# A change to a kernel

A Trainium2 kernel in raw Bass. Each change is traced through the code before it is run; then its result is given, and at the end why.

## The inputs

From the reference program:

~~~python
kernel_name = 'mk_gnn_preln_d4_gnn_r32_91e867'
~~~

The reference program's inputs, by name, type and shape:

~~~text
x: float32 [3125, 96]
src: int32 [100000]
dst: int32 [100000]
edge_attr_32: float32 [100000, 32]
edge_attr_96: float32 [100000, 96]
L1_gnn_W1: float32 [96, 96]
L1_gnn_b1: float32 [96]
L1_gnn_W2: float32 [96, 96]
L1_gnn_b2: float32 [96]
L1_gnn_W3: float32 [96, 96]
L1_gnn_b3: float32 [96]
L2_gnn_W1: float32 [96, 96]
L2_gnn_b1: float32 [96]
L2_gnn_W2: float32 [96, 96]
L2_gnn_b2: float32 [96]
L3_gnn_mW1: float32 [128, 96]
L3_gnn_mb1: float32 [96]
L3_gnn_mW2: float32 [96, 96]
L3_gnn_mb2: float32 [96]
L3_gnn_gW1: float32 [128, 96]
L3_gnn_gb1: float32 [96]
L3_gnn_gW2: float32 [96, 1]
L3_gnn_gb2: float32 [1]
L3_gnn_uW1: float32 [192, 96]
L3_gnn_ub1: float32 [96]
L3_gnn_uW2: float32 [96, 96]
L3_gnn_ub2: float32 [96]
L3_gnn_ln_g: float32 [96]
L3_gnn_ln_b: float32 [96]
~~~

## The kernel

This version passes the check below. Parts that the changes do not touch are left out, as marked.

~~~python
import concourse.bass as bass
from concourse import mybir
from contextlib import ExitStack
N = 3125
D = 96
DE = 32
E = 100000
NP = 125
# ... lines 9 to 14 stand in the diff
NPAIR = ET // 2
CW = N + 3
BANK = 512
HOPS = 10
ALPHA = 0.1
BETA = 0.9
THETA = BETA ** HOPS + ALPHA * sum(BETA ** i for i in range(HOPS))
LIFT = 64.0
EPS = 1e-5
LOADS = 23
FAR = 8192.0
SPAN = 64
RING = 7
LAG = 2
PICKED = 5
FIRST_HALF = 16
EDGES = 4
ON = 2
BY = GT - ON
# ... lines 34 to 37 left out
SLOTS = 3
STEPS = 8191
WIN = 20
NW = -(-N // WIN)
WB = 4
WG = 12
ROUND = 12582912.0
WROW = 28
# ... lines 46 to 51 left out
I32 = mybir.dt.int32
# ... lines 53 to 57 left out
def within(nc, value, most):
    return nc.s_assert_within(value, 0, most, skip_runtime_bounds_check_because=
                              "the tables that the bounds are read from hold it in this range for any edges")
class Chain:
    def __init__(self, engine, sem):
        self.engine, self.sem, self.count = engine, sem, 0
    def __call__(self, instruction):
        self.count += 1
        instruction.then_inc(self.sem, 1)
        self.engine.wait_ge(self.sem, self.count)
# ... lines 68 to 89 left out
class Memory:
    def __init__(self, nc, ctx, stage):
        self.nc, self.ctx, self.stage = nc, ctx, stage
    def sb(self, name, shape, dt):
        return self.ctx.enter_context(self.nc.sbuf_tensor(f"{self.stage}_{name}", shape, dt))
    def ps(self, name, shape, dt):
        return self.ctx.enter_context(self.nc.psum_tensor(f"{self.stage}_{name}", shape, dt))
    def sem(self, name):
        return self.ctx.enter_context(self.nc.semaphore(f"{self.stage}_{name}"))
def count_edges(nc, g, x, src, dst, dst_groups):
    with ExitStack() as ctx:
# ... lines 101 to 111 left out
        wins = work[0:1, 0:2 * (NW // WG + 1) * WROW].bitcast(I32)
        ones = m.sb("ones", [NP, 1], F16)
        low = g["counts"][:, :].bitcast(F32)
        dst_i = low[:, 6000:6000 + ET].bitcast(I32)
# ... lines 116 to 120 left out
        groups_i = low[:NG, 0:1024].bitcast(I32)
# ... lines 122 to 125 left out
        before = low[:, 2600:2728]
# ... lines 127 to 141 left out
        loaded = m.sem("loaded"); made = m.sem("made"); chain = m.sem("chain")
# ... lines 143 to 151 left out
        def slot_parts(of, at):
            slot = within(nc, of.snap(at), BANK)
            return slot, [hot[i][:, bass.ds(slot, WIN * NT)] for i in range(2)], near[:, bass.ds(slot, 256)]
        def windows(of, i, n=WG, lows=False):
            row = wins[0:1, bass.ds(i * WROW, n + 1 + n if lows else n + 1)]
            _, got = nc.values_load_multi_w_load_instructions(
                row, engines=[of], min_val=0, max_val=NW * NPAIR,
                skip_runtime_bounds_check_because="the table is made on the chip from the numbers of pairs")
            return [v & PAIRS for v in got[0:n + 1]], got[n + 1:]
        @block.sync
        def _(sp):
# ... lines 163 to 167 left out
        def _(pool):
            nc.gpsimd.iota(first, [[WIN, NW]], base=0, channel_multiplier=0,
                           allow_small_or_imprecise_dtypes=True).then_inc(made, 1)
            nc.gpsimd.iota(last, [[WIN, NW]], base=WIN - 1, channel_multiplier=0,
                           allow_small_or_imprecise_dtypes=True).then_inc(made, 1)
            nc.gpsimd.iota(tile_no, [[1, GT]], base=0, channel_multiplier=GT,
                           allow_small_or_imprecise_dtypes=True).then_inc(made, 1)
# ... lines 175 to 178 left out
            nc.gpsimd.memset(zeros, 0.0).then_inc(made, 1)
            pool.wait_ge(placed, 4)
            nc.gpsimd.affine_select(out=ident[:, :], in_=ident[:, :], compare_op=ALU.not_equal, fill=1.0,
                                    base=0, pattern=[[-1, 128]], channel_multiplier=1).then_inc(made, 1)
            nc.gpsimd.affine_select(out=before, in_=before, compare_op=ALU.is_gt, fill=0.0,
                                    base=0, pattern=[[1, 128]], channel_multiplier=-1).then_inc(made, 1)
            nc.gpsimd.affine_select(out=starts, in_=starts, compare_op=ALU.is_gt, fill=0.0,
                                    base=0, pattern=[[1, NW + 1]], channel_multiplier=-1).then_inc(made, 1)
            nc.gpsimd.affine_select(out=starts_far, in_=starts_far, compare_op=ALU.is_gt, fill=0.0,
                                    base=-128, pattern=[[1, NW + 1]], channel_multiplier=-1).then_inc(made, 1)
            nc.gpsimd.iota(start_at[:, :], [[-WIN * NT, NW + 2]], base=0, channel_multiplier=0,
                           allow_small_or_imprecise_dtypes=True).then_inc(made, 1)
            nc.gpsimd.iota(iota, [[1, WIN * NT]], base=0, channel_multiplier=0,
                           allow_small_or_imprecise_dtypes=True).then_inc(made, 1)
            nc.gpsimd.iota(pairs2, [[1, 128], [0, 2]], base=0, channel_multiplier=0,
                           allow_small_or_imprecise_dtypes=True).then_inc(made, 1)
        @block.scalar
        def _(act):
# ... lines 197 to 199 left out
            def empty(w, b, wide, end, j=None):
                act.wait_ge(used, end + 2)
                if j is not None:
                    shift_keys(w + 2, j)
                to = g["counts"][0:NP, :].rearrange("p (h w) -> p h w", w=CW)[:, :, bass.ds(w * WIN, wide)]
                got = sums[0:NP, b, 0:WIN * NT].rearrange("p (t h) -> p h t", h=NT)[:, :, 0:wide]
                nc.scalar.activation(to, got, ACT.Copy).then_inc(emptied[b], 1)
# ... lines 207 to 209 left out
            with act.Fori(0, NW // WG) as i:
                bounds, _ = windows(mybir.EngineType.Activation, i)
                for j in range(WG):
                    empty(i * WG + j, j % WB, WIN, bounds[j + 1], j)
            bounds, _ = windows(mybir.EngineType.Activation, NW // WG, NW % WG)
            for j in range(NW % WG):
                w = NW - NW % WG + j
                empty(w, j % WB, min(WIN, N - w * WIN), bounds[j + 1])
# ... lines 218 to 220 left out
        def _(dve):
            link = Chain(dve, chain)
            dve.wait_ge(loaded, 64)
            dve.wait_ge(made, 11)
# ... lines 225 to 236 left out
            numbers = tile_no.unsqueeze(1).to_broadcast(wide)
            link(nc.vector.tensor_tensor(in_hi, in_hi, numbers, ALU.mult))
            link(nc.vector.tensor_scalar(tile_no, tile_no, -(FAR + 1.0), None, ALU.add))
            link(nc.vector.tensor_tensor(in_lo, in_lo, numbers, ALU.mult))
# ... lines 241 to 245 left out
            link(nc.vector.tensor_scalar(strides, strides, 1.0 / SPAN, 0.5 / SPAN - 0.5, ALU.mult, ALU.add))
# ... lines 247 to 263 left out
                link(nc.vector.tensor_reduce(row[:, 0:1], wins_ps[0:n, 256 * a:256 * a + NG], AX, ALU.min))
                link(nc.vector.tensor_reduce(row[:, 1:2], wins_ps[0:n, 256 * a + 128:256 * a + 128 + NG], AX, ALU.max))
                link(nc.vector.tensor_scalar(row[:, 1:2], row[:, 1:2], 1.0, None, ALU.max))
                link(nc.vector.tensor_scalar(row[:, 0:1], row[:, 0:1], FAR, None, ALU.add))
                link(nc.vector.tensor_scalar(row[:, 2:3], row[:, 1:2], -1.0, None, ALU.add))
                link(nc.vector.tensor_tensor(row[:, 0:1], row[:, 0:1], row[:, 2:3], ALU.min))
                link(nc.vector.tensor_tensor(row[:, 1:2], row[:, 1:2], row[:, 0:1], ALU.subtract))
                link(nc.vector.tensor_scalar(row[:, 1:2], row[:, 1:2], 0.5, 0.25, ALU.mult, ALU.add))
                link(nc.vector.tensor_scalar(row[:, 1:2], row[:, 1:2], ROUND, -ROUND, ALU.add, ALU.add))
            dve.sem_inc(spans, 1)
            dve.wait_ge(rows, 1)
            table = wins[:, :].rearrange("a (w k) -> a w k", k=WROW)
            whole, left = NW // WG, NW % WG
            got = wins_ps[0:1, 0:NW + 1]
            low_of = wins_ps[0:1, 160:160 + NW]
            for k in range(WG + 1):
                nc.vector.tensor_copy(table[:, 0:whole, k:k + 1],
                                      got[:, k:k + 1 + WG * (whole - 1)][:, ::WG].unsqueeze(2))
            nc.vector.tensor_copy(table[:, 0:whole, WG + 1:2 * WG + 1],
# ... lines 283 to 289 stand in the diff
            link(nc.vector.tensor_copy(steps[:, :, 2:3], steps_ps[0:1, 128:128 + NG].unsqueeze(2)))
            nc.vector.memset(g["counts"][:, :].rearrange("p (t w) -> p t w", w=CW)[:, :, N:CW], 0.0).then_inc(tables, 1)
            dve.wait_ge(tables, 1)
            at, tile, upto, turn = (dve.alloc_register(k) for k in ("at", "tile", "upto", "turn"))
            dve.reg_mov(at, 0)
            dve.reg_mov(turn, 1)
            def compare(w, j, begin, end, lo):
                nth = dve.snap(w + 1)
                dve.reg_mov(tile, lo)
                dve.reg_mov(upto, end)
                dve.wait_ge(shifted, nth)
                dve.sem_inc(begun, 1)
                with dve.Fori(begin, upto):
                    dve.wait_ge(used, turn)
                    slot, hots, nears = slot_parts(dve, at)
                    now = within(nc, dve.snap(tile), ET - 1)
                    low = src_n[:, bass.ds(now, 2)].unsqueeze(1).to_broadcast([EP, 128, 2])
                    nc.vector.tensor_tensor(nears.rearrange("p (c i) -> p c i", i=2), pairs2, low, ALU.is_equal)
# ... lines 308 to 315 left out
            with dve.Fori(0, NW // WG) as i:
                bounds, lows = windows(mybir.EngineType.DVE, i, lows=True)
                for j in range(WG):
                    compare(i * WG + j, j, bounds[j], bounds[j + 1], lows[j])
            bounds, lows = windows(mybir.EngineType.DVE, NW // WG, NW % WG, lows=True)
# ... lines 321 to 328 left out
        def _(pe):
# ... lines 330 to 332 left out
            pe.wait_ge(made, 11)
            pe.wait_ge(parts, 1)
            for a, (w0, n) in enumerate(part_w):
                nc.tensor.transpose(wins_ps[0:n, 256 * a:256 * a + NG], lo_part[:, w0:w0 + n], ident[0:NG, 0:NG])
                end = nc.tensor.transpose(wins_ps[0:n, 256 * a + 128:256 * a + 128 + NG], hi_part[:, w0:w0 + n],
                                          ident[0:NG, 0:NG])
            end.then_inc(turned, 1)
            pe.wait_ge(spans, 1)
            def row(to, column, matrix, start=True, stop=True):
                return nc.tensor.matmul(to, column, matrix, start=start, stop=stop)
# ... lines 343 to 353 left out
            def gather(nth, b, begin, end):
                pe.reg_mov(upto, end)
# ... lines 356 to 358 left out
                with pe.Fori(begin, upto):
# ... lines 360 to 368 left out
            with pe.Fori(0, NW // WG) as i:
                bounds, _ = windows(mybir.EngineType.PE, i)
                for j in range(WG):
                    gather(i * (WG // WB) + (j // WB + 1), j % WB, bounds[j], bounds[j + 1])
            bounds, _ = windows(mybir.EngineType.PE, NW // WG, NW % WG)
# ... lines 374 to 377 left out
            for m0 in range(NT):
                for k in range(NT):
                    at = k * CW + m0 * NP
                    end = nc.tensor.matmul(table_ps[:, m0:m0 + 1], g["counts"][0:NP, at:at + 128], ones[:, :],
                                           start=(k == 0), stop=(k == NT - 1))
            end.then_inc(degrees, 1)
def power_iterations(nc, g):
    with ExitStack() as ctx:
# ... lines 386 to 404 left out
        def _(act):
# ... lines 406 to 408 left out
            def highs(seen, to):
                for q, (m0, n) in enumerate(GROUPS):
                    act.wait_ge(value, seen + (q + 1))
                    nc.scalar.activation(half[to][:, m0:m0 + n, 0:D], t[:, m0:m0 + n, :],
# ... lines 413 to 423 left out
        def _(dve):
# ... lines 425 to 454 left out
            def hop(done, to):
                for q, (m0, n) in enumerate(GROUPS):
                    g0 = 4 * ((q + to + 1) % 2)
# ... lines 458 to 466 left out
                    nc.vector.tensor_tensor(half[to][:, m0:m0 + n, D:2 * D], v, half[to][:, m0:m0 + n, 0:D],
# ... lines 468 to 473 left out
            for q, (m0, n) in enumerate(GROUPS):
                g0 = 4 * ((q + 1) % 2)
                v, to = t[:, m0:m0 + n, :], x[:, m0:m0 + n, :]
# ... lines 477 to 481 left out
                link(nc.vector.tensor_tensor(to, to, v, ALU.add))
                normalize_relu(nc, link, root_asked, root_done, dve, to, h[:, m0:m0 + n, :], v,
                               s[:, :, m0:m0 + n], q + 3)
        @block.tensor
        def _(pe):
# ... lines 487 to 509 left out
def transpose_counts(nc, g, stage):
    with ExitStack() as ctx:
# ... lines 512 to 516 left out
        full = m.sem("full"); near_out = m.sem("near_out"); far_out = m.sem("far_out"); made = m.sem("made")
# ... lines 518 to 521 left out
        def _(dve):
            nc.vector.tensor_copy(ident[:, :], g["ident"][0:NP, 0:NP]).then_inc(made, 1)
            for c, (a, b, n) in enumerate(chunks):
                dve.wait_ge(full, c + 1)
                got = near[0:NP, c % 4, 0:512].rearrange("p (n w) -> p n w", w=128)[:, 0:n, 0:NP]
                if a is None:
                    for i in range(n):
                        last = nc.vector.tensor_copy(counts[:, b + i, (b + i) * NP:(b + i + 1) * NP], got[:, i, :])
                else:
                    last = nc.vector.tensor_copy(counts[:, b:b + n, a * NP:(a + 1) * NP], got)
                last.then_inc(near_out, 1)
        @block.scalar
        def _(act):
            for c, (a, b, n) in enumerate(chunks):
                if a is not None:
                    act.wait_ge(full, c + 1)
                    got = far[0:NP, c % 4, 0:512].rearrange("p (n w) -> p n w", w=128)[:, 0:n, 0:NP]
                    to = counts[:, a, b * NP:(b + n) * NP].rearrange("p (n w) -> p n w", w=NP)
                    nc.scalar.activation(to, got, ACT.Copy).then_inc(far_out, 1)
        @block.tensor
        def _(pe):
            pe.wait_ge(made, 1)
            for c, (a, b, n) in enumerate(chunks):
                if c >= 4:
                    pe.wait_ge(near_out, c - 3)
                    pe.wait_ge(far_out, c - 3 if chunks[c - 4][0] is not None else far_chunks)
                if a is not None:
                    far_chunks = c + 1
                for i in range(n):
                    at = 128 * i
                    if a is None:
# ... lines 553 to 560 left out
def convolutions(nc, g, weights, biases):
    with ExitStack() as ctx:
# ... lines 563 to 578 left out
        def _(sp):
# ... lines 580 to 587 left out
        def _(act):
# ... lines 589 to 609 left out
        def _(dve):
# ... lines 611 to 614 left out
            for c in range(3):
                for q, (m0, n) in enumerate(GROUPS):
                    k = c * ngr + q
                    dve.wait_ge(mixed, k + 1)
                    got = sums[0:NP, 2 + q % 2, 0:n * 128].rearrange("p (n w) -> p n w", w=128)[:, :, 0:D]
                    nc.vector.tensor_tensor(t[:, m0:m0 + n, :], got, spread(dinv[:, m0:m0 + n], D),
# ... lines 621 to 628 left out
                for q, (m0, n) in enumerate(GROUPS):
# ... lines 630 to 640 left out
                    else:
                        to = x[:, m0:m0 + n, :]
                        link(nc.vector.tensor_tensor(to, to, v, ALU.add))
                        normalize_relu(nc, link, root_asked, root_done, dve, to, v, t[:, m0:m0 + n, :],
# ... lines 645 to 647 left out
        def _(pe):
            for c in range(3):
# ... lines 650 to 668 left out
                    for i in range(n):
                        last = nc.tensor.transpose(sums[0:D, q % 2, i * 128:i * 128 + NP], h[:, m0 + i, :],
                                                   g["ident"][0:NP, 0:NP])
                    last.then_inc(turned, 1)
                    if q >= 1:
                        mix(q - 1)
                mix(ngr - 1)
                for q, (m0, n) in enumerate(GROUPS):
                    k = c * ngr + q
                    if q >= 2:
                        pe.wait_ge(drained, k - 1)
                    if q == 0:
                        pe.wait_ge(value, (c + 1) * ngr)
                    for i in range(n):
                        for j in range(NT):
                            if q == 0 and i == 0 and j % 4 == 0:
                                pe.wait_ge(split, c * ngr + j // 4 + 1)
                            at = j * CW + (m0 + i) * NP
# ... lines 687 to 697 stand in the diff
    return groups // 2 * PICKED + groups % 2 * 2
class GateInputs:
    def __init__(self, nc, ctx, weights):
        m = Memory(nc, ctx, "pre")
        mw1, mb1, mw2, mb2, gw1, gb1, gw2, gb2, uw1, ub1, uw2, ub2, ln_g, ln_b = weights
        self.mw1, self.gw1 = mw1, gw1
        self.iota = m.sb("iota", [EP, N + SPAN], F32)
        self.dst_f = m.sb("dst_f", [EP, ET], F32)
        self.aggT = m.sb("aggT", [D + 1, N + SPAN], F32)
        space = m.sb("space", [EP, NT * PICKED * EP], F32)
        self.pick = space[0:NP, :].bitcast(F16).rearrange("p (s t e) -> p s t e", s=2, t=NT)
        self.hT = space[0:D, 0:N]
        self.first = space[0:NP, 3136:3136 + 2 * 4 * 2 * D].rearrange("p (i n d) -> p i n d", i=2, n=4)
        self.gated = space[:, 4736:4736 + 2 * GT * D].rearrange("p (i k d) -> p i k d", i=2, k=GT)
        self.t = space[0:NP, 6272:6272 + NT * D].rearrange("p (t d) -> p t d", d=D)
        self.gate_pick = space[0:NP, 8704:8704 + NT * ON * EP].bitcast(F16).rearrange("p (t e) -> p t e", t=NT)
        self.parts = m.sb("parts", [NP, NT, 2 * D], F16)
        self.middle = m.sb("middle", [NP, 1], F32)
        self.node_no = m.sb("node_no", [NP, NT], F32)
        self.w1 = m.sb("w1", [D + DE, 2 * D], F32)
        self.wh = m.sb("wh", [D, 2 * D], F32)
        self.we = m.sb("we", [3 * DE, 2 * D], F32)
        self.b1 = m.sb("b1", [NP, 2 * D], F32)
        self.gw2 = m.sb("gw2", [EP, D], F32)
        self.gb2 = m.sb("gb2", [EP, 1], F32)
        self.mw2 = m.sb("mw2", [D + 1, D], F32)
        self.uh = m.sb("uh", [D, D], F32)
        self.ua = m.sb("ua", [D, D], F32)
        self.ub1 = m.sb("ub1", [D, 1], F32)
        self.uw2 = m.sb("uw2", [D, D], F32)
        self.ub2 = m.sb("ub2", [NP, D], F32)
        self.scale = m.sb("scale", [NP, D], F32)
        self.shift = m.sb("shift", [NP, D], F32)
        self.loaded = m.sem("loaded"); self.agg_cleared = m.sem("agg_cleared")
        self.first_out = m.sem("first_out"); self.first_stored = [m.sem(f"first_stored{i}") for i in range(2)]
        self.table = nc.dram_tensor("first_rows", [N, 2 * D], F32, kind="Internal").ap()
        row = lambda v, n: v.unsqueeze(0).to_broadcast([n, v.shape[0]])
        self.loads = [(self.wh[:, 0:D], mw1[0:D, :]), (self.wh[:, D:2 * D], gw1[0:D, :]),
                      (self.w1[:, 0:D], mw1), (self.w1[:, D:2 * D], gw1),
                      (self.b1[:, 0:D], row(mb1, NP)), (self.b1[:, D:2 * D], row(gb1, NP)),
                      (self.gw2[:, :], row(gw2.rearrange("d a -> (d a)"), EP)), (self.gb2[:, :], row(gb2, EP)),
                      (self.mw2[0:D, :], mw2), (self.mw2[D:D + 1, :], row(mb2, 1)),
                      (self.uh[:, :], uw1[0:D, :]), (self.ua[:, :], uw1[D:2 * D, :]),
                      (self.ub1[:, :], ub1.unsqueeze(1)), (self.uw2[:, :], uw2), (self.ub2[:, :], row(ub2, NP)),
                      (self.scale[:, :], row(ln_g, NP)), (self.shift[:, :], row(ln_b, NP))]
def message_layer(nc, g, src_rows, dst, edges, w1, b1, w2, b2, pre):
    with ExitStack() as ctx:
        m = Memory(nc, ctx, "msg")
        x, h, s = g["x"], g["h"], g["s"]
        table, src_i = g["h_rows"], g["src_i"]
# ... lines 748 to 751 left out
        onehot = m.sb("onehot", [EP, LAG, GT, SPAN], F32)
        src_row = m.sb("src_row", [NP, 2, PICKED * EP], I32)
        src_near = m.sb("src_near", [NP, 2, PICKED * EP], F16)
        aggT = m.sb("aggT", [D, N + SPAN], F32)
# ... lines 756 to 762 left out
        dst_i = both[:, 0:ET].bitcast(I32)
        sums = m.ps("sums", [128, 8, BANK], F32)
        total = [sums[0:D, b, 0:SPAN] for b in range(LAG)]
        got = [sums[:, 2, :].rearrange("p (i w) -> p i w", w=256),
               sums[:, 3:5, :].rearrange("p b (i w) -> p (b i) w", w=256)]
        loaded = m.sem("loaded"); made = m.sem("made"); chain = m.sem("chain")
# ... lines 769 to 783 left out
        def _(sp):
# ... lines 785 to 796 left out
            for group in range(NG):
# ... lines 798 to 806 left out
                if group == RING - 1:
                    for to, frm in pre.loads:
                        sp.dma_start(to, frm).then_inc(pre.loaded, 16)
# ... lines 810 to 814 left out
            tiles = pre.table.rearrange("(t p) d -> p t d", p=NP)
# ... lines 816 to 819 left out
        def _(pool):
            nc.gpsimd.memset(middle[:, :], -MIDDLE).then_inc(numbered, 1)
            nc.gpsimd.iota(node_no[:, :], [[NP, NT]], base=-int(MIDDLE), channel_multiplier=1,
                           allow_small_or_imprecise_dtypes=True).then_inc(numbered, 1)
            nc.gpsimd.iota(iota[:, :], [[1, N + SPAN]], base=0, channel_multiplier=0,
                           allow_small_or_imprecise_dtypes=True).then_inc(made, 1)
            nc.gpsimd.memset(aggT[:, N:N + SPAN], 0.0).then_inc(made, 1)
            pool.wait_ge(g["h_stored"], 16 * len(GROUPS))
            for group in range(NG):
# ... lines 829 to 831 left out
                for k in range(GT - len(picked_tiles(group))):
                    at = group * GT + k
                    nc.gpsimd.indirect_dma_start(
                        out=rows[:, r, k, :], out_offset=None, in_=table,
# ... lines 836 to 839 left out
        def _(act):
# ... lines 841 to 892 left out
        def _(dve):
# ... lines 894 to 908 left out
            dve.wait_ge(made, 2)
# ... lines 910 to 912 left out
            def add_edges(group):
                r, n = group % RING, len(picked_tiles(group))
                k = GT - n
                halves, of_edges = got[group % 2][:, 0:n, :], edge[:, group % EDGES, :, :]
                dve.wait_ge(edge_ready[group % EDGES], 16 * (group // EDGES + 1))
                dve.wait_ge(gathered, tiles_picked(group + 1))
                nc.vector.tensor_tensor(rows[:, r, k:GT, :], halves[:, :, 0:D], of_edges[:, k:GT, :],
                                        ALU.add).then_inc(half_placed, 1)
                by_dma = sum(GT - len(picked_tiles(i)) for i in range(r, group + 1, RING))
                dve.wait_ge(rows_ready[r], 16 * by_dma)
                nc.vector.tensor_tensor(rows[:, r, 0:k, :], rows[:, r, 0:k, :], of_edges[:, 0:k, :],
                                        ALU.add).then_inc(added, 1)
                dve.wait_ge(half_placed, group + 1)
                nc.vector.tensor_tensor(rows[:, r, k:GT, :], rows[:, r, k:GT, :], halves[:, :, D:2 * D],
                                        ALU.add).then_inc(placed, 1)
            def add_total(slot, nth):
                to = aggT[:, bass.ds(within(nc, dve.snap(stretch[slot]), N), SPAN)]
                upto = dve.snap(due[slot])
                dve.wait_ge(step_added, nth)
                dve.wait_ge(step_summed, upto)
# ... lines 933 to 939 stand in the diff
                    dve.reg_mov(stretch[slot], at)
                    dve.reg_mov(due[slot], step + 2)
                    nodes = iota[:, bass.ds(at, SPAN)].unsqueeze(1).to_broadcast([EP, GT, SPAN])
                    targets = dst_f[:, group * GT:(group + 1) * GT].unsqueeze(2).to_broadcast([EP, GT, SPAN])
                    nc.vector.tensor_tensor(onehot[:, slot, :, :], nodes, targets,
                                            ALU.is_equal).then_inc(onehot_ready, 1)
# ... lines 946 to 951 stand in the diff
                dve.reg_mov(stretch[slot], N)
                dve.reg_mov(due[slot], 1)
                link(nc.vector.memset(total[slot], 0.0))
            for group in range(NG):
                add_edges(group)
                steps = make_onehots(group)
                c, part = ((group + 3) // 2, (0, FIRST_HALF)) if group % 2 else (group // 2 + 1, (FIRST_HALF, NT))
                if c < NG // 2:
                    make_picks(c, *part)
            for i in range(LAG):
                add_total((NG + i) % LAG, steps + (1 + i))
            dve.wait_ge(step_added, steps + (1 + LAG))
            dve.sem_inc(all_summed, 1)
            def norm_rows(q):
                m0, n = GROUPS[q]
                v, to = t[:, m0:m0 + n, :], x[:, m0:m0 + n, :]
                dve.wait_ge(mixed, q + 1)
                got = sums[0:NP, 4 + q % 2, 0:n * 128].rearrange("p (n w) -> p n w", w=128)[:, :, 0:D]
                nc.vector.tensor_tensor(v, got, b2_sb[:, :].unsqueeze(1).to_broadcast([NP, n, D]),
# ... lines 971 to 974 left out
                link(nc.vector.tensor_tensor(to, to, v, ALU.add))
                normalize_relu(nc, link, root_asked, root_done, dve, to, h[:, m0:m0 + n, :], v,
                               s[:, :, m0:m0 + n], q + 1)
                dve.sem_inc(normed, 1)
            def bias_first(q):
                m0, n = GROUPS[q]
                dve.wait_ge(first_ready, q + 1)
                if q >= 2:
                    dve.wait_ge(pre.first_stored[q % 2], 16 * (q // 2))
                got = sums[0:NP, 0:2, :].rearrange("p b (a d) -> p (b a) d", d=256)
                nc.vector.tensor_tensor(first[:, q % 2, 0:n, :], got[:, 0:n, 0:2 * D],
                                        pre.b1[:, :].unsqueeze(1).to_broadcast([NP, n, 2 * D]),
                                        ALU.add).then_inc(pre.first_out, 1)
            dve.wait_ge(pre.loaded, 16 * LOADS)
            for turn in range(len(GROUPS) + 3):
                if turn < len(GROUPS):
                    norm_rows(turn)
                if turn >= 3:
# ... lines 993 to 998 stand in the diff
                if q >= 2:
                    pe.wait_ge(turned_out, q - 1)
                for i in range(n):
                    last = nc.tensor.transpose(sums[0:D, 4 + q % 2, i * 128:i * 128 + NP], h[:, m0 + i, :],
                                               g["ident"][0:NP, 0:NP])
                last.then_inc(turned, 1)
            def gather_rows(group):
                c = group // 2
                pe.wait_ge(picked, NT * (c + 1))
                if group >= 2:
                    pe.wait_ge(placed, group - 1)
                for n, (i, k) in enumerate(picked_tiles(group)):
                    for j in range(NT):
                        last = nc.tensor.matmul(got[group % 2][:, n, 0:2 * D], pick[:, c % 2, j, i * EP:(i + 1) * EP],
                                                parts[:, j, :], start=(j == 0), stop=(j == NT - 1))
                    last.then_inc(gathered, 1)
            pe.wait_ge(turned_out, len(GROUPS))
            pe.wait_ge(split, 1)
# ... lines 1017 to 1023 stand in the diff
                    pe.wait_ge(onehot_ready, step + 1)
                    for k in range(GT):
                        last = nc.tensor.matmul(total[group % LAG], rows[:, group % RING, k, :],
                                                onehot[:, group % LAG, k, :],
                                                start=(k == 0), stop=(k == GT - 1))
                    last.then_inc(step_summed, 1)
                if group + 2 < NG:
                    gather_rows(group + 2)
            pe.wait_ge(all_summed, 1)
            pe.wait_ge(pre.loaded, 16 * LOADS)
            def hide(q):
                m0, n = GROUPS[q]
                if q >= 2:
                    pe.wait_ge(hidden_out, q - 1)
                nc.tensor.matmul(sums[0:D, 2 + q % 2, 0:n * NP], w1_sb[:, :], aggT[:, m0 * NP:(m0 + n) * NP],
                                 start=True, stop=True).then_inc(hidden, 1)
            def mix(q):
                pe.wait_ge(hidden_out, q + 1)
# ... lines 1042 to 1077 left out
def gated_layer(nc, g, pre, edges_T, on_edges_T, on_src, out):
    with ExitStack() as ctx:
# ... lines 1080 to 1085 left out
        table, first_stored = pre.table, pre.first_stored
# ... lines 1087 to 1089 left out
        onehot = m.sb("onehot", [EP, LAG, GT, SPAN], F32)
        edge = m.sb("edge", [3 * DE, SLOTS, 2, EP], F32)
        inputs = m.sb("inputs", [D + DE, 2, 2 * ON * EP], F32)
        src_row = m.sb("src_row", [NP, 2, 2 * ON * EP], I32)
# ... lines 1094 to 1104 left out
        total = [sums[0:D + 1, b, 0:SPAN] for b in (3, 4)]
        collected = [sums[0:D, b, :] for b in (5, 6)]
        product = sums[:, 7, 0:ON * 2 * D].rearrange("p (k d) -> p k d", k=ON)
        stored = m.sem("stored"); made = m.sem("made"); chain = m.sem("chain")
# ... lines 1109 to 1126 left out
        def _(sp):
            def load_edges(group):
                to = edge[:, group % SLOTS, :, :].rearrange("p h e -> p (h e)")
                sp.dma_start(to, edges_T[group, :, :]).then_inc(edge_ready[group % SLOTS], 16)
# ... lines 1131 to 1158 left out
        def _(pool):
            nc.gpsimd.memset(passed[:, :, :, D:D + 1], 1.0).then_inc(made, 1)
            nc.gpsimd.memset(ones[:, :], 1.0).then_inc(made, 1)
            nc.gpsimd.memset(bias[:, :, :], 0.0).then_inc(made, 1)
            for i in range(2):
                pool.wait_ge(first_stored[i], 16 * ((len(GROUPS) + 1 - i) // 2))
            for group in range(NG):
# ... lines 1166 to 1168 left out
                for k in range(BY):
                    at = group * GT + k
                    nc.gpsimd.indirect_dma_start(
                        out=rows[:, r, k, :], out_offset=None, in_=table,
# ... lines 1173 to 1180 left out
        def _(act):
# ... lines 1182 to 1238 left out
        def _(dve):
            link = Chain(dve, chain)
            dve.wait_ge(loaded, 16 * LOADS)
            dve.wait_ge(made, 3)
# ... lines 1243 to 1268 left out
            def add_edges(group):
                turn, r = divmod(group, RING)
                dve.wait_ge(rows_ready[r], 16 * BY * (turn + 1))
                dve.wait_ge(edge_mixed, group + 1)
                to = rows[:, r, :, :].rearrange("p (h k) d -> p h k d", h=2)
                products = sums[:, 0:3, 0:4 * D].rearrange("p k (h d) -> p h k d", h=2)
                nc.vector.tensor_tensor(to, to, products, ALU.add).then_inc(added, 1)
            def sum_gates(group):
                values = gated[:, group % 2, :, :]
                dve.wait_ge(gate_in, 2 * (group + 1))
                nc.vector.tensor_tensor(values, values, gw2_sb[:, :].unsqueeze(1).to_broadcast([EP, GT, D]),
                                        ALU.mult).then_inc(weighed, 1)
                dve.wait_ge(weighed, group + 1)
                nc.vector.reduce_sum(gate[:, group % 3, :], values, AX).then_inc(gate_sum, 1)
            def add_total(slot, nth):
                to = aggT[:, bass.ds(within(nc, dve.snap(stretch[slot]), N), SPAN)]
                upto = dve.snap(due[slot])
                dve.wait_ge(step_added, nth)
                dve.wait_ge(step_summed, upto)
                nc.vector.scalar_tensor_tensor(out=to, in0=total[slot], scalar=0.5, in1=to,
                                               op0=ALU.mult, op1=ALU.add).then_inc(step_added, 1)
# ... lines 1290 to 1296 stand in the diff
                    dve.reg_mov(stretch[slot], at)
                    dve.reg_mov(due[slot], step + 2)
                    nodes = iota[:, bass.ds(at, SPAN)].unsqueeze(1).to_broadcast([EP, GT, SPAN])
                    targets = dst_f[:, group * GT:(group + 1) * GT].unsqueeze(2).to_broadcast([EP, GT, SPAN])
                    open_by = gate[:, group % 3, :].unsqueeze(2).to_broadcast([EP, GT, SPAN])
                    hot = onehot[:, slot, :, :]
                    nc.vector.tensor_tensor(hot, nodes, targets, ALU.is_equal).then_inc(onehot_made, 1)
                    dve.wait_ge(onehot_made, step + 1)
                    nc.vector.scalar_tensor_tensor(out=hot, in0=open_by, scalar=1.0, in1=hot,
# ... lines 1306 to 1311 stand in the diff
            for slot in range(LAG):
                dve.reg_mov(stretch[slot], N)
                dve.reg_mov(due[slot], 1)
                link(nc.vector.memset(total[slot], 0.0))
            make_picks(1, 0)
            make_picks(1, 1)
            for turn in range(NG + 2):
                if turn < NG:
                    add_edges(turn)
                if 0 < turn <= NG:
                    sum_gates(turn - 1)
                if turn > 1:
                    steps = make_onehots(turn - 2)
                if (turn + 4) // 2 < NG // 2:
                    make_picks((turn + 4) // 2, turn % 2)
            for i in range(LAG):
                add_total((NG + i) % LAG, steps + (1 + i))
            dve.wait_ge(step_added, steps + (1 + LAG))
            dve.sem_inc(all_summed, 1)
# ... lines 1331 to 1333 left out
            total_of, var, root, inv, tmp = (s[:, i, :] for i in range(5))
            for q, (m0, n) in enumerate(GROUPS):
                v, d, sq = (a[:, m0:m0 + n, :] for a in (t, h, square))
                dve.wait_ge(mixed, q + 1)
                got = sums[0:NP, 2 + q % 2, 0:n * 128].rearrange("p (n w) -> p n w", w=128)[:, :, 0:D]
                nc.vector.tensor_tensor(v, got, v, ALU.add).then_inc(mixed_out, 1)
                dve.wait_ge(mixed_out, q + 1)
                link(nc.vector.reduce_sum(total_of[:, m0:m0 + n], v, AX))
                link(nc.vector.scalar_tensor_tensor(out=d, in0=spread(total_of[:, m0:m0 + n], D), scalar=-1.0 / D,
                                                    in1=v, op0=ALU.mult, op1=ALU.add))
                link(nc.vector.tensor_tensor(sq, d, d, ALU.mult))
                link(nc.vector.reduce_sum(var[:, m0:m0 + n], sq, AX))
            link(nc.vector.tensor_scalar(var, var, 1.0 / D, EPS, ALU.mult, ALU.add))
            inverse_root(nc, link, root_asked, root_done, dve, var, root, inv, tmp, 1)
            for m0, m1 in CHUNKS:
                d, wide = h[:, m0:m1, :], [NP, m1 - m0, D]
                link(nc.vector.tensor_tensor(d, d, spread(inv[:, m0:m1], D), ALU.mult))
                link(nc.vector.tensor_tensor(d, d, scale_sb[:, :].unsqueeze(1).to_broadcast(wide), ALU.mult))
# ... lines 1352 to 1357 stand in the diff
            nc.tensor.transpose(sums[0:D, 6, 0:D + 1], mw2_sb[:, :], g["ident"][0:D + 1, 0:D + 1]).then_inc(joined, 1)
            pe.wait_ge(joined_out, 1)
            nc.tensor.matmul(sums[0:D + 1, 7, 0:D], mw2T[:, :], ua[:, :], start=True, stop=True).then_inc(joined, 1)
            def mix_edges(group):
                pe.wait_ge(edge_ready[group % SLOTS], 16 * (group // SLOTS + 1))
                if group:
                    pe.wait_ge(added, group)
                for half in range(2):
                    for k in range(3):
                        at = slice(DE * k, DE * (k + 1))
                        last = nc.tensor.matmul(sums[:, k, 2 * D * half:2 * D * (half + 1)],
                                                edge[at, group % SLOTS, half, :], we[at, :], start=True, stop=True)
                last.then_inc(edge_mixed, 1)
            def collect(c, part):
                pe.wait_ge(picked, NT * c + (CUT, NT)[part])
                if c >= 2:
                    pe.wait_ge(collected_out, c - 1)
                for j in range(*((0, CUT), (CUT, NT))[part]):
                    for i in range(2):
                        last = nc.tensor.matmul(collected[c % 2], parts[:, j, i * D:(i + 1) * D], pick[:, j, :],
                                                start=(j == 0 and i == 0), stop=(j == NT - 1 and i == 1))
                last.then_inc(gathered, 1)
            def mix_inputs(group):
                c = group // 2
                pe.wait_ge(collected_out, c + 1)
                pe.wait_ge(on_edge_ready[c % 2], 16 * (c // 2 + 1))
                if group:
                    pe.wait_ge(on_used, group)
                nc.tensor.matmul(product, ones[:, :], bias[:, :, :], start=True, stop=False)
                for i in range(ON):
                    at = (group % 2 * ON + i) * EP
                    last = nc.tensor.matmul(product[:, i, :], inputs[:, c % 2, at:at + EP], w1[:, :],
# ... lines 1390 to 1396 stand in the diff
                    pe.wait_ge(onehot_ready, step + 1)
                    for k in range(GT):
                        last = nc.tensor.matmul(total[group % LAG], passed[:, group % KEPT, k, :],
                                                onehot[:, group % LAG, k, :],
                                                start=(k == 0), stop=(k == GT - 1))
                    last.then_inc(step_summed, 1)
            mix_edges(0)
            pe.wait_ge(joined_out, 2)
            pe.wait_ge(split, 1)
            collect(0, 0)
            collect(0, 1)
            pe.wait_ge(bias_set, 1)
            mix_inputs(0)
            collect(1, 0)
            for turn in range(NG + 2):
                if turn + 1 < NG:
                    mix_edges(turn + 1)
                if (turn + 3) // 2 < NG // 2:
# ... lines 1415 to 1427 left out
                                 start=False, stop=True).then_inc(hidden, 1)
            hide(0)
            for q, (m0, n) in enumerate(GROUPS):
                if q + 1 < len(GROUPS):
                    hide(q + 1)
                pe.wait_ge(hidden_out, q + 1)
                if q >= 2:
                    pe.wait_ge(mixed_out, q - 1)
                for i in range(n):
                    last = nc.tensor.matmul(sums[0:NP, 2 + q % 2, i * 128:i * 128 + D],
                                            hid[:, q % 2, i * NP:(i + 1) * NP], uw2_sb[:, :], start=True, stop=True)
                last.then_inc(mixed, 1)
def build(nc, x, src, src_rows, on_src, dst, dst_groups, weights, biases, edges_96, edges_32, on_edges_32, l2, l3,
          out, probe=None):
    with ExitStack() as ctx:
        m = Memory(nc, ctx, "all")
        g = {}
        g["x"] = m.sb("x", [NP, NT, D], F32)
# ... lines 1446 to 1452 stand in the diff
        with ExitStack() as dense:
            m = Memory(nc, dense, "dense")
            g["counts"] = m.sb("counts", [128, NT * CW], F16)
            g["work"] = m.sb("work", [128, 2 * NT * 2 * D], F16)
            g["work32"] = g["work"][:, :].bitcast(F32)
            g["indeg"] = m.sb("indeg", [NP, NT], F32)
            count_edges(nc, g, x, src, dst, dst_groups)
            if probe: probe(nc, g, 0)
            with nc.sbuf_tensor("dense_t", [NP, NT, D], F32) as t:
                g["t"] = t
                transpose_counts(nc, g, "turn")
                power_iterations(nc, g)
                if probe: probe(nc, g, 1)
                transpose_counts(nc, g, "back")
                convolutions(nc, g, weights, biases)
                if probe: probe(nc, g, 2)
        pre = GateInputs(nc, ctx, l3)
        message_layer(nc, g, src_rows, dst, edges_96, *l2, pre)
# ... lines 1471 to 1476 left out
def kernel(**inputs):
    import numpy as np
    import concourse.bacc as bacc
    from concourse.bass_utils import run_bass_kernel_spmd
# ... lines 1481 to 1483 left out
    src, dst = padded(inputs["src"], 0), padded(inputs["dst"], N)
# ... lines 1485 to 1505 left out
    out = nc.dram_tensor("out", (N, D), F32, kind="ExternalOutput").ap()
# ... lines 1507 to 1511 left out
~~~

## The check

Each version is built for the chip and then run in the instruction-level simulator with its race detector on. The run must end, and the outputs must be finite and agree with the reference within bounds. A version can fail by a data race, a semaphore race, a deadlock, NaN or inf, wrong values, a read of memory that it has not written, or a refusal by the build. The simulator fills memory that was never written with NaN and refuses most reads of bytes that still belong to an earlier tile.

## Change 1, to the kernel above

~~~diff
--- before.py
+++ after.py
@@ -9,6 +9,7 @@
 NT = N // NP
 EP = 128
 GT = 8
+AT_ONCE = 4
 NG = 98
 ET = NG * GT
 SUB = 4
@@ -283,7 +284,7 @@
                                   low_of[:, 0:WG * whole].rearrange("a (w k) -> a w k", k=WG))
             nc.vector.tensor_copy(table[:, whole, 0:left + 1], got[:, WG * whole:NW + 1])
             link(nc.vector.tensor_copy(table[:, whole, left + 1:2 * left + 1], low_of[:, WG * whole:NW]))
-            steps = g["steps"][:, :].rearrange("a (n k) -> a n k", k=4)
+            steps = g["steps"][:, :].rearrange("a (n k) -> a n k", k=3)
             bounds = steps_ps[0:1, 0:NG + 1].unsqueeze(2)
             nc.vector.tensor_copy(steps[:, :, 0:1], bounds[:, 0:NG, :])
             nc.vector.tensor_copy(steps[:, :, 1:2], bounds[:, 1:NG + 1, :])
@@ -687,11 +688,17 @@
                             last = nc.tensor.matmul(sums[:, 4 * (q % 2) + i, 0:3 * D], counts[0:NP, at:at + 128],
                                                     parts[:, j, :], start=(j == 0), stop=(j == NT - 1))
                     last.then_inc(summed, 1)
-def group_steps(nc, g, of, group):
-    _, (begin, end, base) = nc.values_load_multi_w_load_instructions(
-        g["steps"][0:1, group * 4:group * 4 + 3], engines=[of], min_val=0, max_val=NG * (N // SPAN + 1),
-        skip_runtime_bounds_check_because="the table is made on the chip from node numbers up to N")
-    return begin & STEPS, end & STEPS, base
+class GroupSteps:
+    def __init__(self, nc, g, of):
+        self.nc, self.g, self.of, self.got = nc, g, of, []
+    def __call__(self, group):
+        if group % AT_ONCE == 0:
+            end = min(group + AT_ONCE, NG) * 3
+            _, self.got = self.nc.values_load_multi_w_load_instructions(
+                self.g["steps"][0:1, group * 3:end], engines=[self.of], min_val=0, max_val=NG * (N // SPAN + 1),
+                skip_runtime_bounds_check_because="the table is made on the chip from node numbers up to N")
+        begin, end, base = self.got[group % AT_ONCE * 3:group % AT_ONCE * 3 + 3]
+        return begin & STEPS, end & STEPS, base
 def picked_tiles(group):
     return [(0, GT - 2), (1, GT - 1)] if group % 2 == 0 else [(2, GT - 3), (3, GT - 2), (4, GT - 1)]
 def tiles_picked(groups):
@@ -933,7 +940,7 @@
                 nc.vector.tensor_tensor(to, to, total[slot], ALU.add).then_inc(step_added, 1)
             def make_onehots(group):
                 slot = group % LAG
-                begin, end, base = group_steps(nc, g, mybir.EngineType.DVE, group)
+                begin, end, base = steps_of(group)
                 with dve.Fori(begin, end) as step:
                     add_total(slot, step + 1)
                     at = within(nc, base + (step - begin) * SPAN, N)
@@ -946,6 +953,7 @@
                 if group >= LAG:
                     dve.sem_inc(rows_free, 1)
                 return end
+            steps_of = GroupSteps(nc, g, mybir.EngineType.DVE)
             stretch = [dve.alloc_register(f"msg_stretch{i}") for i in range(LAG)]
             due = [dve.alloc_register(f"msg_due{i}") for i in range(LAG)]
             for slot in range(LAG):
@@ -993,6 +1001,7 @@
                     bias_first(turn - 3)
         @block.tensor
         def _(pe):
+            steps_of = GroupSteps(nc, g, mybir.EngineType.PE)
             pe.sem_inc(step_summed, 1)
             pe.sem_inc(step_added, 1)
             for q, (m0, n) in enumerate(GROUPS):
@@ -1017,7 +1026,7 @@
             gather_rows(0)
             gather_rows(1)
             for group in range(NG):
-                begin, end, _ = group_steps(nc, g, mybir.EngineType.PE, group)
+                begin, end, _ = steps_of(group)
                 pe.wait_ge(sent, group + 1)
                 with pe.Fori(begin, end) as step:
                     pe.wait_ge(step_added, step + 2)
@@ -1290,7 +1299,7 @@
             def make_onehots(group):
                 slot = group % LAG
                 dve.wait_ge(gate_out, group + 1)
-                begin, end, base = group_steps(nc, g, mybir.EngineType.DVE, group)
+                begin, end, base = steps_of(group)
                 with dve.Fori(begin, end) as step:
                     add_total(slot, step + 1)
                     at = within(nc, base + (step - begin) * SPAN, N)
@@ -1306,6 +1315,7 @@
                                                    op0=ALU.add, op1=ALU.mult).then_inc(onehot_ready, 1)
                 dve.sem_inc(group_done, 1)
                 return end
+            steps_of = GroupSteps(nc, g, mybir.EngineType.DVE)
             stretch = [dve.alloc_register(f"stretch{i}") for i in range(LAG)]
             due = [dve.alloc_register(f"due{i}") for i in range(LAG)]
             dve.wait_ge(joined_out, 2)
@@ -1352,6 +1362,7 @@
                 nc.vector.tensor_tensor(x[:, m0:m1, :], x[:, m0:m1, :], d, ALU.add).then_inc(written, 1)
         @block.tensor
         def _(pe):
+            steps_of = GroupSteps(nc, g, mybir.EngineType.PE)
             pe.sem_inc(step_summed, 1)
             pe.sem_inc(step_added, 1)
             pe.wait_ge(loaded, 16 * LOADS)
@@ -1390,7 +1401,7 @@
                                             start=False, stop=(i == ON - 1))
                 last.then_inc(on_mixed, 1)
             def sum_messages(group):
-                begin, end, _ = group_steps(nc, g, mybir.EngineType.PE, group)
+                begin, end, _ = steps_of(group)
                 pe.wait_ge(rows_used, group + 1)
                 with pe.Fori(begin, end) as step:
                     pe.wait_ge(step_added, step + 2)
@@ -1446,7 +1457,7 @@
         g["h"] = m.sb("h", [NP, NT, D], F32)
         g["s"] = m.sb("s", [NP, 5, NT], F32)
         g["ident"] = m.sb("ident", [128, 128], F32)
-        g["steps"] = m.sb("steps", [1, NG * 4], I32)
+        g["steps"] = m.sb("steps", [1, NG * 3], I32)
         g["src_i"] = m.sb("src_i", [EP, ET], I32)
         g["h_rows"] = nc.dram_tensor("h_rows", [N, D], F32, kind="Internal").ap()
         g["h_stored"] = m.sem("h_stored")
~~~

### Trace

1. The hunks, in order.
- Hunk 1 adds `AT_ONCE = 4`.
- Hunk 2 views `g["steps"]` in `count_edges` with `k=3` in place of `k=4`; the three VectorE copies from `steps_ps` write through this view.
- Hunk 3 replaces `group_steps` by the class `GroupSteps`: one `values_load_multi_w_load_instructions` per four groups, up to 12 values, kept in `self.got`.
- Hunks 4 and 5: VectorE of `message_layer` calls `steps_of(group)` and creates `steps_of`.
- Hunks 6 and 7: TensorE of `message_layer`, the same.
- Hunks 8 and 9: VectorE of `gated_layer`, the same.
- Hunks 10 and 11: TensorE of `gated_layer`, the same.
- Hunk 12 shrinks `g["steps"]` from `[1, NG * 4]` to `[1, NG * 3]` int32.
No semaphore, PSUM bank or wait is added or removed.

2. Shape of the table. NG = 98, so the tensor holds 294 int32 values, 1176 bytes, down from 1568. The rearrange `"a (n k) -> a n k", k=3` gives n = 294 / 3 = 98. SBUF use shrinks, so no space sum is needed.

3. Writers. Does every element get written under the new view? `steps[:, :, 0:1]` takes `bounds[:, 0:NG, :]`, `steps[:, :, 1:2]` takes `bounds[:, 1:NG + 1, :]`, and `steps[:, :, 2:3]` takes `steps_ps[0:1, 128:128 + NG]`. Each is `[1, 98, 1]` on both sides. Group n lands at elements 3n, 3n + 1, 3n + 2: group 0 at 0 to 2, group 50 at 150 to 152, group 97 at 291 to 293. The three copies write disjoint elements, now with a step of 3 elements, each at a multiple of 4 bytes. All 294 elements are written. This matters because the new load reads a contiguous run across groups; with `k=4` it would have met an unwritten fourth column, and hunks 2 and 12 together remove that column.

4. Order of writes and reads. The third copy sits inside `link(...)`, which increments `chain` and waits for it. The readers are in `message_layer` and `gated_layer`, three stages later in `build`. The new loads stand at the same program points as the old loads of groups 0, 4, 8 and so on, so no read moves ahead of the old read of group 0 on any engine. Nothing printed writes `g["steps"]` after `count_edges`, so reading the values of groups 1 to 3 at the time of group 0 returns the same numbers.

5. The load ranges, by hand. Group 0: `end = min(4, 98) * 3 = 12`, slice 0:12. Group 4: slice 12:24. Group 48: slice 144:156. Group 96: 96 % 4 = 0, `end = min(100, 98) * 3 = 294`, slice 288:294, six values, ending exactly at the tensor's end. The `min` closes the question of an overrun on the last load.

6. Picking from `self.got`. The slice is parsed as `(group % AT_ONCE) * 3`, since `%` and `*` bind left to right. Group 1 takes `got[3:6]`, elements 3 to 5, which step 3 gave to group 1. Group 3 takes `got[9:12]`. Group 50 takes `got[6:9]` of the load at 144, elements 150 to 152. Group 97 takes `got[3:6]` of six values, elements 291 to 293. Order within a triple is begin, end, base as before, and the masks `& STEPS` are unchanged.

7. The class keeps state, so are the calls ascending, and does each start at a multiple of four? In `message_layer`, VectorE calls `make_onehots(group)` for `group in range(NG)`, and TensorE calls `steps_of(group)` in `for group in range(NG)`. In `gated_layer`, VectorE calls `make_onehots(turn - 2)` for `turn > 1`, turn 2 to 99, so groups 0 to 97 in order. The call of `sum_messages` on TensorE is in the lines left out; the printed semaphore counts inside it (`rows_used, group + 1`, `step_added, step + 2`) rise with the group, which fits only an ascending order. Each of the four bodies builds its own `GroupSteps` with its own engine, so `self.got` of one engine is never handed to another.

8. Name binding. `steps_of` is assigned after the definition of `make_onehots` but in the same enclosing `_(dve)`, and before the loops that call it; the closure finds it at call time. In both TensorE bodies it is the first line. All calls are at Python level outside any `Fori`, so each load is emitted once, in straight-line code. The diff replaces four uses of `group_steps`; a fifth could only be in lines left out, and none is printed.

9. Lifetime of the loaded values. Values for group 3 are loaded before the `Fori` of group 0 and must survive three loops, with `add_edges` and `make_picks` in between on VectorE. Can anything printed overwrite them? The `reg_mov` lines write only `stretch[slot]` and `due[slot]`, registers allocated by name. `begin & STEPS` forms a new value and leaves the loaded one alone. The loop counter `step` starts from that masked value. The next load rebinds `self.got` only at group 4, after the last use of `got[9:12]` has been emitted. The returned `end` of the last group, used in `steps + (1 + i)`, comes from the load at group 96, and no load follows it.

10. Register pressure. Up to 12 loaded values are live at once in place of 3. On VectorE they come on top of 2 `stretch`, 2 `due`, the counter, `begin`, `end`, `at` and the snaps of `add_total`, about 22 to 25 in all. The Trainium skill does not say how many registers a sequencer has. The printed code gives a measure: `windows(..., lows=True)` loads `n + 1 + n` = 25 values in one call on VectorE and holds them across twelve `Fori` loops beside `at`, `tile`, `upto`, `turn` and an outer counter, about 30 live values. TensorE there loads `n + 1` = 13 values beside its own registers, against 12 here plus `begin`, `end` and `step`. The new load width and live count lie within those figures. Whether registers allocated by name in earlier stages remain held is not visible in the printed lines; the margin is thinnest in `gated_layer`.

11. Neighbours of the loads. In `gated_layer` the load follows `dve.wait_ge(gate_out, group + 1)`; on TensorE it precedes `pe.wait_ge(sent, group + 1)` or `pe.wait_ge(rows_used, group + 1)`. The removed function held no wait and no increment, so none goes with it. Loop trip counts are the same numbers as before, hence `step_added`, `step_summed` and `onehot_ready` reach the same values at the same points.

12. Weighing. Layout, ranges and indices agree for the first, middle and last groups, and no synchronisation changed. The riskiest new access is the load at group 96, which would run to element 300 but is held to 294 by `end = min(group + AT_ONCE, NG) * 3`; the contiguous read finds no unwritten element because of `k=3`. The remaining exposure is a refusal over registers, which the 25-value load of `windows` makes unlikely. The version is expected to pass.

Verdict before the run: it passes the check (chance of passing: 85 in 100).

### Result

The version passed the check. It also gave the right result on a Trainium2 chip.

## Why change 1 passed

A near version read memory that it had not written, or went out of bounds:

~~~text
RuntimeError: Attempt to read data for sbuf tensor all_steps (id: 10) accessed memory that's partially uninitialized
~~~

From that version to this one:

~~~diff
--- before.py
+++ after.py
@@ -285,5 +285,5 @@
             nc.vector.tensor_copy(table[:, whole, 0:left + 1], got[:, WG * whole:NW + 1])
             link(nc.vector.tensor_copy(table[:, whole, left + 1:2 * left + 1], low_of[:, WG * whole:NW]))
-            steps = g["steps"][:, :].rearrange("a (n k) -> a n k", k=4)
+            steps = g["steps"][:, :].rearrange("a (n k) -> a n k", k=3)
             bounds = steps_ps[0:1, 0:NG + 1].unsqueeze(2)
             nc.vector.tensor_copy(steps[:, :, 0:1], bounds[:, 0:NG, :])
@@ -694,9 +694,9 @@
     def __call__(self, group):
         if group % AT_ONCE == 0:
-            end = min(group + AT_ONCE, NG) * 4 - 1
+            end = min(group + AT_ONCE, NG) * 3
             _, self.got = self.nc.values_load_multi_w_load_instructions(
-                self.g["steps"][0:1, group * 4:end], engines=[self.of], min_val=0, max_val=NG * (N // SPAN + 1),
+                self.g["steps"][0:1, group * 3:end], engines=[self.of], min_val=0, max_val=NG * (N // SPAN + 1),
                 skip_runtime_bounds_check_because="the table is made on the chip from node numbers up to N")
-        begin, end, base = self.got[group % AT_ONCE * 4:group % AT_ONCE * 4 + 3]
+        begin, end, base = self.got[group % AT_ONCE * 3:group % AT_ONCE * 3 + 3]
         return begin & STEPS, end & STEPS, base
 def picked_tiles(group):
@@ -1458,5 +1458,5 @@
         g["s"] = m.sb("s", [NP, 5, NT], F32)
         g["ident"] = m.sb("ident", [128, 128], F32)
-        g["steps"] = m.sb("steps", [1, NG * 4], I32)
+        g["steps"] = m.sb("steps", [1, NG * 3], I32)
         g["src_i"] = m.sb("src_i", [EP, ET], I32)
         g["h_rows"] = nc.dram_tensor("h_rows", [N, D], F32, kind="Internal").ap()
~~~

The risk lies in the wider load of `GroupSteps`: it reads one contiguous run of `g["steps"]` across up to four groups, where the old load took three values of one group. Only three copies fill the table, `steps[:, :, 0:1]`, `steps[:, :, 1:2]` and `steps[:, :, 2:3]`. With `k=3` and `[1, NG * 3]` they cover all 294 elements, so every slice from 0:12 to 288:294 holds written values.

The near version kept `k=4` and `[1, NG * 4]` and loaded `group * 4:end` with `end = min(group + AT_ONCE, NG) * 4 - 1`. Its first load is 0:15. The `- 1` drops only element 15; elements 3, 7 and 11, the fourth column, have no writer. That matches "all_steps (id: 10) accessed memory that's partially uninitialized". The message does not name the load; it is likely one for group 0 in `message_layer`. The original kernel had the same gap, but `group * 4:group * 4 + 3` stepped over it.

The rule comes from the message and the check: every loaded byte must have been written, even if its value is discarded. The near version's `self.got` slice discards those values, so it would likely compute correctly on a chip (not run).

The trace in hindsight. One count is off: step 4 puts the readers "three stages later", but `build` makes four stage calls between `count_edges` and `message_layer` (`transpose_counts` twice, `power_iterations`, `convolutions`); the conclusion of the step does not depend on the number. Step 3 decided it: it counted all 294 elements as written and noted that with `k=4` the contiguous load would meet an unwritten fourth column, which is the near version's fault. Steps 5 and 6 closed the last load at 288:294 and the index for group 97. Step 4 relied on ordering between stages, step 7 on the call of `sum_messages`, and step 8 on there being no fifth use of `group_steps`, all in left-out lines. Step 10 estimated the live registers by guess and by comparison with `windows`. The pass settles these doubts: the build accepted the 12-value loads and the results were right.

To carry over. When per-row loads from an on-chip table are merged into one contiguous load over several rows, list every element of the new slice and find its writer; a padding column that the narrow loads skipped now gets read.
